# A change to a kernel

A Trainium2 kernel in raw Bass. Each change is traced through the code before it is run; then its result is given, and at the end why.

## The inputs

From the reference program:

~~~python
kernel_name = 'mk_gnn_ffn_d4_gnn_r32_3b1894'
~~~

The reference program's inputs, by name, type and shape:

~~~text
x: float32 [256, 768]
src: int32 [8192]
dst: int32 [8192]
edge_type_34: int32 [8192]
L0_gnn_W1: float32 [768, 6144]
L0_gnn_a_src1: float32 [8, 768]
L0_gnn_a_dst1: float32 [8, 768]
L0_gnn_b1: float32 [6144]
L0_gnn_W2: float32 [6144, 768]
L0_gnn_a_src2: float32 [1, 768]
L0_gnn_a_dst2: float32 [1, 768]
L0_gnn_b2: float32 [768]
L0_ffn_fc1_w: float32 [96, 768]
L0_ffn_fc1_b: float32 [96]
L0_ffn_fc2_w: float32 [768, 96]
L0_ffn_fc2_b: float32 [768]
L0_ffn_gate_pair: float32 [6, 2, 768]
L0_ffn_atom_in_w: float32 [5, 96, 768]
L0_ffn_atom_in_b: float32 [5, 96]
L0_ffn_atom_out_w: float32 [5, 768, 96]
L0_ffn_atom_out_b: float32 [5, 768]
L0_ffn_balance_bias: float32 [6, 2]
L1_gnn_W1: float32 [768, 6144]
L1_gnn_a_src1: float32 [8, 768]
L1_gnn_a_dst1: float32 [8, 768]
L1_gnn_b1: float32 [6144]
L1_gnn_W2: float32 [6144, 768]
L1_gnn_a_src2: float32 [1, 768]
L1_gnn_a_dst2: float32 [1, 768]
L1_gnn_b2: float32 [768]
L1_ffn_W1: float32 [512, 768]
L1_ffn_b1: float32 [512]
L1_ffn_W2: float32 [768, 512]
L1_ffn_b2: float32 [768]
L1_ffn_Wo: float32 [768, 768]
L1_ffn_bo: float32 [768]
L1_ffn_gamma: float32 [768]
L1_ffn_beta: float32 [768]
L2_gnn_W: float32 [768, 768]
L2_gnn_b: float32 [768]
L2_ffn_router_w: float32 [768, 8]
L2_ffn_router_b: float32 [8]
L2_ffn_w1: float32 [8, 768, 64]
L2_ffn_w2: float32 [8, 768, 64]
L2_ffn_w3: float32 [8, 64, 768]
L3_gnn_W_rel: float32 [34, 768, 768]
L3_gnn_W_root: float32 [768, 768]
L3_gnn_b_rgcn: float32 [768]
L3_gnn_W_gcn: float32 [768, 768]
L3_gnn_b_gcn: float32 [768]
L3_ffn_Wr: float32 [768, 8]
L3_ffn_br: float32 [8]
L3_ffn_W1: float32 [8, 768, 96]
L3_ffn_b1: float32 [8, 96]
L3_ffn_W2: float32 [8, 96, 768]
L3_ffn_b2: float32 [8, 768]
L3_ffn_ln_g: float32 [768]
L3_ffn_ln_b: float32 [768]
~~~

## The kernel

This version passes the check below. Parts that the changes do not touch are left out, as marked.

~~~python
from contextlib import ExitStack, contextmanager
import numpy as np
import concourse.bass as bass
from concourse import mybir
FP32 = mybir.dt.float32
BF16 = mybir.dt.bfloat16
FP32R = mybir.dt.float32r
INT32 = mybir.dt.int32
UINT32 = mybir.dt.uint32
ALU = mybir.AluOpType
ACT = mybir.ActivationFunctionType
AX = mybir.AxisListType
P = 128
N = 256
M = N // P
D = 768
K = D // P
# ... lines 18 to 21 left out
HEADS = 8
REL = 34
# ... lines 24 to 30 left out
NCLS, ATOMS, FH = 6, 5, 96
# ... lines 32 to 36 left out
class Steps:
    def __init__(self, eng, sem):
        self.eng, self.sem, self.base, self.n = eng, sem, 0, 0
# ... lines 40 to 44 left out
    def loop(self, first, last, each):
        before = self.n
# ... lines 47 to 51 left out
def gnn_ffn_kernel(nc, t):
    ctx = ExitStack()
    with ctx:
        def sb(name, shape, dt=FP32):
            return ctx.enter_context(nc.sbuf_tensor(name, shape, dt))
        def sem(name):
            return ctx.enter_context(nc.semaphore(name))
# ... lines 59 to 61 left out
        x_sb = sb("x_sb", [P, M, D])
        xT_hi = sb("xT_hi", [P, K, N], FP32R)
        xT_lo = sb("xT_lo", [P, K, N], FP32R)
        h_hi = sb("h_hi", [P, M, D], FP32R)
        h_lo = sb("h_lo", [P, M, D], FP32R)
# ... lines 67 to 69 left out
        h_sb = z_b[:, :, :].rearrange("p (m a) n -> p m (a n)", m=M)
        neg_b = sb("neg_b", [P, K, N])
        xn = neg_b[:, :, :].rearrange("p (m a) n -> p m (a n)", m=M)
# ... lines 73 to 85 left out
        zero = sb("zero", [P, 512], BF16)
# ... lines 87 to 106 left out
        cntT_hi = sb("cntT_hi", [P, M, N], FP32R)
        cntT_lo = sb("cntT_lo", [P, M, N], FP32R)
        dinv = sb("dinv", [P, M])
# ... lines 110 to 119 left out
        mv = sb("mv", [P, M, 2])
        std = sb("std", [P, M])
        rstd = sb("rstd", [P, M])
# ... lines 123 to 132 left out
        rw = sb("rw", [P, K * 8])
        rw_hi = sb("rw_hi", [P, K * 8], FP32R)
        rw_lo = sb("rw_lo", [P, K * 8], FP32R)
# ... lines 136 to 145 left out
        xinv = sb("xinv", [P, M])
# ... lines 147 to 158 left out
        bank = [ctx.enter_context(nc.psum_tensor(f"bank{i}", [P, 512], FP32)) for i in range(8)]
# ... lines 160 to 165 left out
        w_low = [sem("w_low_0"), sem("w_low_1")]
        w_used = sem("w_used")
# ... lines 168 to 179 left out
        e_cntT, e_deg, e_std, e_dinv = sem("e_cntT"), sem("e_deg"), sem("e_std"), sem("e_dinv")
        e_cntT_high, e_cntT_low = sem("e_cntT_high"), sem("e_cntT_low")
        seeded = sem("seeded")
        ln_var, ln_std, ln_xn, ln_t, ln_high, ln_low = [sem("ln_" + s) for s in ("var", "std", "xn", "t", "high", "low")]
# ... lines 184 to 187 left out
        att_mm, z_kept, z_neg, z_exp, elu = sem("att_mm"), sem("z_kept"), sem("z_neg"), sem("z_exp"), sem("elu")
        sum_mm, att2_mm, out_ready = sem("sum_mm"), sem("att2_mm"), sem("out_ready")
        f_mm = [sem(f"ffn{s}_mm") for s in range(4)]
        f_act = [sem(f"ffn{s}_act") for s in range(4)]
# ... lines 192 to 198 stand in the diff
        w_gathered, ld_excess = [sem("w_gathered_0"), sem("w_gathered_1")], sem("ld_excess")
        x_high, x_low = sem("x_high"), sem("x_low")
        stored = sem("stored")
        C_GAT, C_FFN0, C_FFN1, C_GCN2, C_FFN2, C_ROOT, C_REL, C_GCN3, C_FFN3 = (0, 20), 18, 38, 41, 42, 45, 46, 81, 82
        def nth(c):
            return c - 1 if c < C_GAT[1] else c - 3
        NTH_GAT = (0, 18)
        def half_of(c):
            return (c + 1) % 2 if c in (C_FFN0, C_FFN0 + 1) else c % 2
# ... lines 208 to 210 left out
        WHOLE = (P, (3, 3), D)
        def used(c):
            return c + 3
        NCONST = 8
        LD_MID = {1: 16 * 3, 2: 16 * 6, 3: 16 * 11}
        def row_tiles(dram, n):
            return dram.rearrange("(k p) n -> p k n", p=n)
        def flat(ap):
# ... lines 219 to 227 stand in the diff
            return bank[TURNED[i][m][half]][:, 0:3 * P].rearrange("p (k n) -> p k n", k=3)
        SUMMED = [(0, SUM_BANKS[0][1]), (1, SUM_BANKS[1][1]), (0, SUM_BANKS[0][0]), (1, SUM_BANKS[1][0])]
        HT3 = [[flat(ap[0:HID3 + 1, 2 * j:2 * j + 2, :]) for ap in (hid_hi, hid_lo)] for j in range(3)] + \
              [[ap[0:HID3 + 1, 0, 0:512] for ap in (h_hi, h_lo)]]
# ... lines 232 to 234 left out
        REL_BANKS = [[(0, 0, 512, 0), (2, 0, 256, 512)], [(1, 0, 512, 0), (6, 0, 256, 512)]]
# ... lines 236 to 238 left out
        def _(sp):
            sp.dma_start(x_sb[:, :, :], row_tiles(t["x"], P)).then_inc(ld_x, 16)
            for j, name in enumerate(("src", "dst", "edge_type_34")):
                sp.dma_start(edge_i[:, j, :], t[name]).then_inc(ld_edge, 16)
            def load(n, dram, shape=WHOLE):
                rows_, tiles, cols = shape
                even = rows_ - rows_ % 16
                for p in range(2):
                    part = row_tiles(dram, rows_)[:, p * tiles[0]:p * tiles[0] + tiles[p], :]
                    sp.wait_ge(w_high[p], n)
                    sp.wait_ge(w_low[p], n)
                    sp.dma_start(w_in[0:even, p, 0:tiles[p], 0:cols], part[0:even]).then_inc(w_full[p], 16)
                    if even < rows_:
                        sp.dma_start(w_in[even:rows_, p, 0:tiles[p], 0:cols], part[even:rows_]).then_inc(w_row[p], 16)
# ... lines 253 to 286 left out
            sp.dma_start(t["out"][0:P, :], x_sb[:, 0, :]).then_inc(stored, 16)
            for j in range(2):
                sp.wait_ge(out_ready, j + 2)
                sp.dma_start(t["out"][P:N, j * HALF:(j + 1) * HALF], x_sb[:, 1, j * HALF:(j + 1) * HALF]).then_inc(stored, 16)
            sp.wait_ge(stored, 16 * 3)
        @block.gpsimd
        def _(pool):
# ... lines 294 to 296 left out
            pool.memset(zero[:, :], 0.0).then_inc(consts, 1)
            pool.memset(hat[:, :], 1.0).then_inc(w_used, 2)
            pool.memset(first[:, :], 0.0).then_inc(b_taken, 1)
            for p in range(2):
                pool.memset(small[:, p:p + 1], 0.0).then_inc(w_high[p], 1)
                pool.memset(small[:, 2 + p:3 + p], 0.0).then_inc(w_low[p], 1)
# ... lines 303 to 347 left out
            for p in range(2):
                pool.wait_ge(w_high[p], n)
                pool.wait_ge(w_low[p], n)
# ... lines 351 to 354 left out
                if p == 0:
                    pool.wait_ge(e_added, 16 * ET + 16)
                    pool.wait_ge(r_count, REL - 1)
# ... lines 358 to 362 left out
        def _(pe):
            def mm(out, lhsT, rhs, start=True, stop=True, **kw):
                return pe.matmul(out, lhsT, rhs, start=start, stop=stop, **kw)
            def mm3(outs, lhsT, start, stop, **kw):
                for a in range(2):
                    for out, rhs in outs:
                        for b in range(2 - a):
                            last = mm(out, lhsT[a], rhs[b], start and a + b == 0, stop and a == 1, **kw)
                return last
            def part(hi, lo, *idx):
                return hi[idx], lo[idx]
# ... lines 374 to 376 left out
            def chunk(c):
                weights(nth(c))
# ... lines 379 to 382 left out
            def idle(b, n):
                for _ in range(n):
                    mm(bank[b][:, :], zero[:, 0:P], zero[:, :])
            def turn_tile(i, m, n=0):
                idle(TURNED[i][m][0], n)
                pe.wait_ge(ln_xn, 2 * i + m + 1)
                for half in range(2):
                    for k in range(3):
                        last = pe.transpose(bank[TURNED[i][m][half]][:, k * P:(k + 1) * P],
                                            xn[:, m, (3 * half + k) * P:(3 * half + k + 1) * P], ident[:, :])
                    last.then_inc(ln_t, 1)
            def of_tile(i, m):
                def ready(k):
                    if m == 0 and k % 3 == 0:
                        pe.wait_ge(ln_low, 4 * i + k // 3 + 1)
                    if m == 1 and k == 0:
                        pe.wait_ge(ln_low, 4 * i + 4)
                    if m == 0 and k == 4 and i > 0:
                        turn_tile(i, 1)
                return ready
# ... lines 403 to 407 left out
            def pair(mark, before, k):
                if k % 2 == 0:
                    pe.wait_ge(mark, before + k // 2 + 1)
            def nodes(m, banks, lhs, rhs, ready=lambda k: None):
                n = len(lhs)
                for k in range(n):
                    ready(k)
                    last = mm3([(bank[b][:, c0:c1], rhs(k, o, o + c1 - c0)) for (b, c0, c1, o) in banks[m]],
                               lhs[k], k == 0, k == n - 1)
                return last
            def node_tile(hi, lo, m, ks):
                return [(hi[:, k, m * P:(m + 1) * P], lo[:, k, m * P:(m + 1) * P]) for k in range(ks)]
            def of_w(half, rows_=P):
                return lambda k, c0, c1: (w_hi[0:rows_, half, k, c0:c1], w_lo[0:rows_, half, k, c0:c1])
            def of_h(sm, c0, c1):
                return h_hi[:, sm, c0:c1], h_lo[:, sm, c0:c1]
# ... lines 424 to 437 left out
            def gat(layer, between=None):
                c0, n0, b0 = C_GAT[layer], NTH_GAT[layer], layer * HEADS
# ... lines 440 to 457 left out
                def down(h, n, i0, i1):
                    for i in range(i0, i1):
# ... lines 460 to 464 left out
                        last = mm3([(bank[b][:, c0_:c1], of_w(1 - layer)(k, o, o + c1 - c0_)) for (b, c0_, c1, o) in SUM_BANKS[m]],
                                   part(hid_hi, hid_lo, slice(0, P), k, slice(m * P, (m + 1) * P)), False,
                                   False, skip_group_check=True)
                    if i1 == M * K:
                        last.then_inc(w_used, 1)
                def down_last(h, n):
# ... lines 471 to 473 left out
                    for j in range(3):
# ... lines 475 to 477 left out
                        for m, (b, c0_, c1, o) in SUMMED:
# ... lines 479 to 484 left out
                            if b == 1:
                                last.then_inc(w_used, 2)
# ... lines 487 to 518 left out
                if layer == 0:
# ... lines 520 to 523 left out
                    mm(bank[4][0:NCLS, K * 2 * NCLS:(K + 1) * 2 * NCLS], ones[0:2 * NCLS, 0:NCLS], gdiag[:, :]).then_inc(gp_turned, 1)
# ... lines 525 to 528 left out
                for m in range(M):
                    nodes(m, NODE_BANKS, [part(aT_hi, aT_lo, slice(0, P), sm, slice(m * P, (m + 1) * P)) for sm in range(M)],
                          of_h).then_inc(att2_mm, 1)
# ... lines 532 to 536 left out
            def count_batch(b):
# ... lines 538 to 540 left out
                for g in range(G):
                    for m in range(M):
                        last = mm(bank[m][:, 0:N + REL], all_dst[:, b % RING, g, m * P:(m + 1) * P], all_src[:, b % RING, g, :],
                                  False, False, skip_group_check=True)
                last.then_inc(e_used, 1)
            def count(step_of):
# ... lines 547 to 552 left out
                for m, banks in ((0, (5, 6)), (1, (3, 4))):
                    for k in range(K):
                        last = step_of(m, banks, k)
                        if k == K - 1:
                            last.then_inc(*((h_mm, 1) if m == 0 else (w_used, 2)))
# ... lines 558 to 575 left out
            last.then_inc(f_mm[0], 1)
# ... lines 577 to 584 left out
            last.then_inc(w_used, 1)
# ... lines 586 to 590 left out
            mm(bank[5][0:FH + 1, 0:2 * NCLS], ones[0:NCLS, 0:FH + 1], flat(wdiag[:, :, :])).then_inc(f_mm[0], 1)
# ... lines 592 to 595 left out
            nodes(0, NODE_BANKS, [hid0[0]] + [(ZT[0][:, d * P:(d + 1) * P], ZT[1][:, d * P:(d + 1) * P]) for d in range(ATOMS)],
                  of_w(0, FH + 1)).then_inc(f_mm[0], 1)
            pe.wait_ge(e_cntT_low, 1)
            nodes(1, NODE_BANKS, [hid0[1]], of_w(0, FH + 1)).then_inc(w_used, 1)
# ... lines 600 to 614 left out
            chunk(C_FFN1)
            columns(INNER // P, 0, xT_hi, xT_lo, K, 3, (f_mm[1], w_used), of_both(3))
            chunk(C_FFN1 + 1)
            columns(K, 1, hid_hi, hid_lo, INNER // P, 5, (f_mm[1], f_mm[1], w_used), lambda k: pair(f_dve[1], 0, k))
# ... lines 619 to 640 stand in the diff
                               part(xT_hi, xT_lo, slice(0, P), k, slice(m * P, (m + 1) * P)), k == 0, k == K - 1)
                def both(k):
                    ready(k)
                    if m == 0:
                        route_step(k)
                    elif k < 3:
                        route_step(2 * k)
                        last = route_step(2 * k + 1)
# ... lines 649 to 657 stand in the diff
                    last = mm3([(bank[((3, 5), (4, 7))[m][half]][:, :], of_w(half)(k, 0, INNER))],
                               part(xT_hi, xT_lo, slice(0, P), k, slice(m * P, (m + 1) * P)), k == 0, k == K - 1)
# ... lines 660 to 667 stand in the diff
            pe.wait_ge(x_many, 1)
            mm(bank[1][:, 0:2], ones[:, :], many[:, 0:2]).then_inc(x_type, 1)
            for m in range(M):
                idle(2, 4 if m else 0)
                pe.wait_ge(f_dve[2], 2 + m)
                for j in range(2):
                    for k in (2 * j, 2 * j + 1):
                        last = pe.transpose(bank[3 + j][:, (k % 2) * N + m * P:(k % 2) * N + (m + 1) * P],
                                            flat(neg_b[:, 2 * m:2 * m + 2, :])[:, k * P:(k + 1) * P], ident[:, :])
                    if m == 1:
                        last.then_inc(f_mm[2], 1)
            chunk(C_FFN2 + 2)
# ... lines 680 to 686 stand in the diff
                    ready(k)
                    last = mm3([(bank[b][:, c0:c1], of_w(half)(k, o, o + c1 - c0)) for (b, c0, c1, o) in REL_BANKS[m]],
# ... lines 689 to 696 stand in the diff
                    for k in (2 * j, 2 * j + 1):
                        for sm in range(M):
                            for b, h in enumerate(of_h(sm, k * P, (k + 1) * P)):
                                last = mm(bank[3 + j][:, (k % 2) * N:(k % 2 + 1) * N], h, REL_C[half][:, sm, :],
                                          sm + b == 0, sm + b == 2)
                    last.then_inc(r_mm, 1)
            def excess():
                pe.wait_ge(r_count, REL + 1)
# ... lines 705 to 711 left out
            def relation(r, half, following):
                pe.wait_ge(r_low, r * 3 + 3)
                weights(r + nth(C_REL))
                pe.wait_ge(r_acc, r * 2 + 1)
                product(0, node_tile(*REL_T[half], 0, K), half).then_inc(r_out, 1)
                following()
                pe.wait_ge(r_acc, r * 2 + 2)
                product(1, node_tile(*REL_T[half], 1, K), half).then_inc(w_used, 1)
# ... lines 720 to 725 left out
            relation(REL - 2, 0, lambda: mean(REL - 1, 1))
            relation(REL - 1, 1, excess)
            pe.wait_ge(r_low, REL * 3 + 3)
# ... lines 729 to 741 stand in the diff
                for j in range(4):
                    for e in (2 * j, 2 * j + 1):
                        last = pe.transpose(bank[HT3_BANKS[j]][0:HID3 + 1, (e % 2) * N + m * P:(e % 2) * N + (m + 1) * P],
                                            ge[:, m, e, :], ident[:, :])
                    if m == 1:
                        last.then_inc(f_mm[3], 1)
# ... lines 748 to 756 left out
            nodes(0, NODE_BANKS, hidden(0), w_out, hidden_low).then_inc(w_used, 1)
            for j, mark in enumerate((f_mm[3], w_used)):
                nodes(0, [[(6 + j, 0, HALF, j * HALF)]], hidden(1), w_out).then_inc(mark, 1)
        @block.scalar
        def _(act):
# ... lines 762 to 769 left out
            def row_bc(out, dram, mark):
                act.dma_start(out, dram.partition_broadcast(P)).then_inc(mark, 16)
# ... lines 772 to 774 left out
            def load_key(b):
                act.wait_ge(b_same, b)
                act.dma_start(flat(key_row[:, :, :]), key_rows[bass.ds(b, 1), :].rearrange("a n -> (a n)").partition_broadcast(P)).then_inc(ld_key, 16)
# ... lines 778 to 780 left out
            def keep(out, ps, mark, func=ACT.Copy, **kw):
                act.activation(out, ps, func, **kw).then_inc(mark, 1)
            odd_rows = [0, 0]
            def high(n, free, half, shape=WHOLE, parts=(0, 1), loaded=None):
                rows_, tiles, cols = shape
                act.wait_ge(w_used, free)
# ... lines 787 to 792 left out
            def high_chunk(c, parts=(0, 1)):
                high(nth(c), used(c - 2), half_of(c), SHAPES.get(c, WHOLE), parts, nth(c) - (1 if c > C_REL + REL else 0))
            deviations = [0]
            def deviation(*tiles):
                for m in tiles:
                    deviations[0] += 1
                    act.wait_ge(ln_var, deviations[0])
                    keep(std[:, m:m + 1], mv[:, m, 1:2], ln_std, ACT.Sqrt, bias=LN_EPS)
            def evict_tile(i, m):
                for half in range(2):
                    act.wait_ge(ln_t, 4 * i + 2 * m + half + 1)
                    keep(turned_half(xT_hi, m, half), turned_bank(i, m, half), ln_high)
            def tile_by_tile(i):
                for m in range(M):
                    deviation(m)
                    evict_tile(i, m)
# ... lines 809 to 818 left out
            def gat(layer, after):
                c0, n0, b0 = C_GAT[layer], NTH_GAT[layer], layer * HEADS
                def head(h, ahead, first_head=False, last_head=False):
                    u = h + 9 * layer
                    for m in range(0 if layer or not first_head else M, M):
                        if m == 0:
                            act.wait_ge(h_mm, h + (HEADS * layer + 1))
                        else:
                            act.wait_ge(w_used, h * 2 + used(c0))
# ... lines 828 to 833 left out
                    def kept(j):
                        act.wait_ge(att_mm, a + (j + 1))
                        for k in (2 * j, 2 * j + 1):
                            last = act.activation(z_b[:, k, :], bank[(5, 3, 4)[j]][:, (k % 2) * N:(k % 2 + 1) * N], ACT.Identity,
                                                  bias=b1_head[:, k:k + 1])
# ... lines 839 to 871 left out
                for i, (m, (b, c0_, c1, o)) in enumerate(SUMMED):
                    act.wait_ge(*((w_used, used(c0 + 17)) if b == 1 else (sum_mm, 2 * layer + max(i, 1))))
# ... lines 874 to 893 left out
            for b in range(1, ET // G):
# ... lines 895 to 902 left out
                if b == 11:
                    act.wait_ge(w_used, used(0))
# ... lines 905 to 910 left out
            act.dma_start(flat(key_row[:, :, :]), key_rows[0, :].partition_broadcast(P)).then_inc(ld_key, 16)
# ... lines 912 to 919 left out
            act.wait_ge(f_mm[0], 1)
# ... lines 921 to 924 left out
            for a in range(ATOMS):
                keep(hat[0:FH, a * NCLS:(a + 1) * NCLS], bank[6][0:FH, a * NCLS:(a + 1) * NCLS], f_act[0], ACT.Gelu,
                     bias=sbias[0:FH, a + 1:a + 2])
            act.wait_ge(w_used, used(C_FFN0))
            keep(hrow[0:FH, :], bank[4][0:FH, 0:N], f_act[0], ACT.Gelu, bias=sbias[0:FH, 0:1])
            act.wait_ge(f_dve[0], 4)
            keep(ZT[0], zt, f_act[0])
# ... lines 932 to 938 stand in the diff
            tile_by_tile(3)
            row_bc(hbias_bc[:, :], t["L1_ffn_bo"], ld_mid)
            row_bc(gamma_bc[:, :], t["L1_ffn_gamma"], ld_mid)
            row_bc(beta_bc[:, :], t["L1_ffn_beta"], ld_mid)
            row_bc(bias_bc[:, :], t["L2_gnn_b"], ld_bias)
            for c in range(INNER // P):
                act.wait_ge(*((f_mm[1], 1) if c < 2 else (w_used, used(C_FFN1))))
                for out in (z_b, hid_hi):
                    keep(out[:, c, :], bank[3 + c // 2][:, (c % 2) * N:(c % 2 + 1) * N], f_act[1], ACT.Relu,
                         bias=sbias[:, 6 + c:7 + c])
            high_chunk(C_FFN1 + 2)
            for c in range(K):
                act.wait_ge(*((f_mm[1], 2 + c // 2) if c < 4 else (w_used, used(C_FFN1 + 1))))
                for out in (neg_b, xT_hi):
# ... lines 953 to 977 stand in the diff
            act.wait_ge(w_used, used(C_FFN2))
            for m in range(M):
                keep(flat(z_b[:, 2 * m:2 * m + 2, :]), bank[3 + m][:, :], f_act[2], ACT.Silu)
            high_chunk(C_FFN2 + 2)
            for j in range(2):
                act.wait_ge(f_mm[2], 3 + j)
# ... lines 984 to 991 left out
            for m in range(M):
                act.wait_ge(*((f_mm[2], 5) if m == 0 else (w_used, used(C_FFN2 + 2))))
                for (b, c0, c1, o) in NODE_BANKS[m]:
# ... lines 995 to 1003 stand in the diff
                    act.wait_ge(r_count, r + 1)
                    load_counts(r + 2, half)
                high(r + nth(C_REL), r + used(C_REL - 2), half)
# ... lines 1007 to 1014 left out
            for p in range(2):
                act.wait_ge(w_gathered[p], 48)
                high(REL + nth(C_REL), REL + used(C_REL - 2), 0, parts=(p,), loaded=REL + nth(C_REL) - 1)
            for j in range(3):
# ... lines 1019 to 1040 stand in the diff
            for m in range(M):
                act.wait_ge(f_dve[3], 2 + m)
                keep(h_sb[:, m, :], h_sb[:, m, :], f_act[3], ACT.Gelu_apprx_tanh)
            high_chunk(C_FFN3 + 2)
            for j in range(4):
                act.wait_ge(f_mm[3], 3 + j)
# ... lines 1047 to 1049 left out
        def _(dve):
            step = Steps(dve, dve_step)
            add_, mul, mx = ALU.add, ALU.mult, ALU.max
            def tt(out, a, b, op):
                return dve.tensor_tensor(out, a, b, op)
            def ts(out, a, s1, op0, s2=None, op1=None):
                return dve.tensor_scalar(out, a, s1, s2, op0, op1) if op1 is not None else dve.tensor_scalar(out, a, s1, None, op0)
            def dot(out, a, b, acc, op0=mul, op1=add_):
                return dve.tensor_tensor_reduce(out=out, in0=a, in1=b, scale=1.0, scalar=0.0, op0=op0, op1=op1, accum_out=acc)
            def low_of(out, whole, high_, mark):
                tt(out, whole, high_.bitcast(FP32), ALU.subtract).then_inc(mark, 1)
            def low(n, half, shape=WHOLE, parts=(0, 1)):
# ... lines 1062 to 1066 left out
            def low_chunk(c, parts=(0, 1)):
                low(nth(c), half_of(c), SHAPES.get(c, WHOLE), parts)
            moments_taken = [0]
            def moments(buf, m):
# ... lines 1071 to 1073 left out
                dve.bn_aggr(mv[:, m, :], flat(stats[:, m, :, :])).then_inc(ln_var, 1)
                moments_taken[0] += 1
                dve.wait_ge(ln_std, moments_taken[0])
                step(dve.reciprocal(rstd[:, m:m + 1], std[:, m:m + 1]))
            def stats_of(m):
                for j in range(2):
                    last = dve.bn_stats(stats[:, m, j, :], x_sb[:, m, j * HALF:(j + 1) * HALF])
# ... lines 1081 to 1090 stand in the diff
                    low_of(turned_half(xT_lo, m, half), turned_bank(i, m, half), turned_half(xT_hi, m, half), ln_low)
            def biased(bias):
                dve.wait_ge(ld_bias, 16 * (bias + 1))
                for m in range(M):
                    last = tt(x_sb[:, m, :], x_sb[:, m, :], bias_bc[:, :], add_)
                step(last)
            def boundary(i, stream, bias=None, after_first=lambda: None, before_last=lambda: None):
                step(stream(0))
                stats_of(0)
                step(stream(1))
                scaled(0)
                stats_of(1)
                low_tile(i, 0)
                after_first()
                scaled(1)
                before_last()
                low_tile(i, 1)
                if bias is not None:
                    biased(bias)
            def tile_kept(u, m, mark, together=False):
                dve.wait_ge(mark, u * 4 + (m + 3 if together else 2 * m + 2))
# ... lines 1112 to 1150 left out
            def batch_firsts(b):
# ... lines 1152 to 1160 left out
                ts(again[:, :], first[:, :], DUPLICATE, ALU.is_ge).then_inc(b_first, 1)
            def gat(layer):
                c0, n0 = C_GAT[layer], NTH_GAT[layer]
                step(ts(flat(mask[:, :, :]), flat(cnt[:, layer, :, :]), 0.0, ALU.is_equal, NONE, mul))
                def head(h, first_head=False, last_head=False):
# ... lines 1166 to 1171 left out
                    def negative(j):
                        dve.wait_ge(z_kept, a + (j + 1))
                        ts(flat(neg_b[:, 2 * j:2 * j + 2, :]), flat(z_b[:, 2 * j:2 * j + 2, :]), 0.0, ALU.min).then_inc(z_neg, 1)
                    def unit(j):
                        dve.wait_ge(z_exp, a + (j + 1))
                        dve.scalar_tensor_tensor(flat(neg_b[:, 2 * j:2 * j + 2, :]), flat(neg_b[:, 2 * j:2 * j + 2, :]), -1.0,
                                                 flat(z_b[:, 2 * j:2 * j + 2, :]), add_, mx).then_inc(elu, 1)
# ... lines 1179 to 1207 left out
                if layer == 0:
                    dve.wait_ge(ld_gate, 16)
                    step(dot(junk[0:2 * NCLS, :], gp, gp, gnorm[:, 0:1]))
                    ts(gdiag[:, :], ident[0:2 * NCLS, 0:2 * NCLS], gnorm[:, 0:1], mul).then_inc(gp_diag, 1)
# ... lines 1212 to 1214 left out
                def stream(m):
                    dve.wait_ge(att2_mm, 2 * layer + m + 1)
                    return to_stream(m)
# ... lines 1218 to 1231 left out
            dve.scalar_tensor_tensor(key[:, :], key[:, :], float(N), edge_f[:, 1, :], mul, add_).then_inc(key_made, 1)
            low_tile(0, 0)
            low_tile(0, 1)
            ts(edge_f[:, 0, :], edge_f[:, 0, :], -1.0, mul, 1.0, add_).then_inc(e_src, 1)
# ... lines 1236 to 1260 left out
            dve.tensor_copy(rdeg[:, 0, :], bank[0][:, N:N + REL]).then_inc(e_mask, 1)
# ... lines 1262 to 1286 left out
            def squares():
                dve.wait_ge(ln_xn, 2 * 1 + 1)
# ... lines 1289 to 1302 left out
            tt(gate[:, 22:23], gate[:, 20:21], gate[:, 21:22], ALU.subtract).then_inc(f_dve[0], 1)
# ... lines 1304 to 1314 left out
            dve.reciprocal(dinv[:, :], sd[:, :]).then_inc(e_dinv, 1)
            dve.wait_ge(f_act[0], 2 + ATOMS)
            dve.wait_ge(f_mm[0], 2)
# ... lines 1318 to 1323 left out
            dve.wait_ge(f_act[0], 3 + ATOMS)
            dve.memset(hrow[:, 0:NCLS], 0.0).then_inc(f_dve[0], 1)
            dve.wait_ge(f_act[0], 4 + ATOMS)
# ... lines 1327 to 1334 stand in the diff
                return to_stream(m)
            boundary(2, ffn0_out, 1)
            gat(1)
            def plus_beta():
# ... lines 1339 to 1351 stand in the diff
            low_chunk(C_FFN1 + 1, parts=(1,))
            for j in range(2):
                dve.wait_ge(f_act[1], 4 * j + 4)
                low_of(hid_lo[:, 2 * j:2 * j + 2, :], z_b[:, 2 * j:2 * j + 2, :], hid_hi[:, 2 * j:2 * j + 2, :], f_dve[1])
# ... lines 1356 to 1367 left out
            step(tt(many[:, 2:3], many[:, 2:3], many[:, 3:4], add_))
            ts(many[:, 0:1], many[:, 2:3], float(D), mul)
            ts(many[:, 1:2], many[:, 2:3], float(N), mul).then_inc(x_many, 1)
# ... lines 1371 to 1403 stand in the diff
            def first_max(p, o):
                step(dve.tensor_reduce(lg[:, o, :, 0], lg[:, p, :, :], AX.X, mx))
                step(tt(lg[:, o + 1, :, :], lg[:, p, :, :], bc(lg[:, o, :, 0:1]), ALU.is_equal))
                step(tt(lg[:, o + 1, :, :], lg[:, o + 1, :, :], i8, mul))
                step(dve.tensor_reduce(lg[:, o + 2, :, 0], lg[:, o + 1, :, :], AX.X, ALU.min))
                step(tt(lg[:, o + 3, :, :], i8, bc(lg[:, o + 2, :, 0:1]), ALU.is_equal))
            def route(s):
                dve.wait_ge(f_mm[s], s - 1)
# ... lines 1412 to 1414 left out
                tt(lg[:, 1, :, :], lg[:, 0, :, :], bc(lg[:, 15, :, 0:1]), ALU.subtract).then_inc(f_dve[s], 1)
# ... lines 1416 to 1423 left out
            for m, b in enumerate((5, 7)):
                dve.wait_ge(f_act[2], 2 + m)
                dve.wait_ge(*((f_mm[2], 2) if m == 0 else (w_used, used(C_FFN2 + 1))))
# ... lines 1427 to 1429 left out
                tt(hm, hm, lg[:, 7, m, :].unsqueeze(2).to_broadcast([P, EXP2, HID2]), mul).then_inc(f_dve[2], 1)
# ... lines 1431 to 1434 left out
            def counts(half, landed):
                dve.wait_ge(ld_ct[half], landed)
                ts(flat(REL_C[half][:, :, :]), flat(ct[:, half, :, :]), EXACT, ALU.min).then_inc(r_count, 1)
# ... lines 1438 to 1443 left out
            def gated_out(m):
                dve.wait_ge(f_act[2], 7 + 2 * m)
                return dve.scalar_tensor_tensor(x_sb[:, m, :], outb[:, m, :], lg[:, 4, m, 0:1], x_sb[:, m, :], mul, add_)
            step(gated_out(0))
# ... lines 1448 to 1457 stand in the diff
                dve.wait_ge(ld_excess, landed)
                step(ts(flat(prob[:, :, :]), flat(ct[:, 0, :, :]), -EXACT, add_, 0.0, mx))
                tt(REL_C[0][:, :, 0:P], prob[:, :, 0:P], prob[:, :, P:N], add_).then_inc(r_count, 1)
            def summed(u, m):
                dve.wait_ge(*((r_out, u + 1) if m == 0 else (w_used, u + used(C_ROOT))))
            def root(m):
# ... lines 1464 to 1466 left out
                last.then_inc(r_acc, 1)
            def weighted(m, banks, weight):
                for (b, c0, c1, o) in banks:
                    xs = xn[:, m, o:o + c1 - c0]
                    last = dve.scalar_tensor_tensor(xs, bank[b][:, c0:c1], weight, xs, mul, add_)
                return last
            def accumulate(r, m):
                summed(r + 1, m)
                weighted(m, REL_BANKS[m], rinv[:, m, bass.ds(r, 1)]).then_inc(r_acc, 1)
# ... lines 1476 to 1485 left out
            dve.wait_ge(r_acc, 2)
# ... lines 1487 to 1490 left out
            with dve.Fori(1, REL // 2) as i:
                for half in range(2):
                    r = i * 2 + half
                    counts(half, i * 16 + 16)
                    dve.wait_ge(r_acc, r * 2 - 1)
# ... lines 1496 to 1500 left out
            dve.wait_ge(r_acc, REL * 2 - 1)
# ... lines 1502 to 1504 left out
            for j in range(3):
                dve.wait_ge(r_high, REL * 3 + (j + 1))
                low_of(REL_T[0][1][:, 2 * j:2 * j + 2, 0:P], bank[3 + j][:, 0:N].rearrange("p (k n) -> p k n", k=2),
                       REL_T[0][0][:, 2 * j:2 * j + 2, 0:P], r_low)
            accumulate(REL - 1, 1)
            low_chunk(C_GCN3)
# ... lines 1511 to 1523 stand in the diff
            first_max(8, 9)
            step(tt(lg[:, 13, :, 0], lg[:, 4, :, 0], lg[:, 9, :, 0], add_))
            step(dve.reciprocal(lg[:, 13, :, 1], lg[:, 13, :, 0]))
            step(tt(lg[:, 7, :, :], lg[:, 7, :, :], bc(lg[:, 4, :, 0:1]), mul))
# ... lines 1528 to 1531 left out
            for m in range(M):
                dve.wait_ge(*((f_mm[3], 1) if m == 0 else (w_used, used(C_FFN3))))
# ... lines 1534 to 1536 left out
            for m in range(M):
                dve.wait_ge(f_act[3], 2 + m)
                dve.tensor_copy(ge[:, m, :, HID3], lg[:, 14, m, :])
                tt(ge[:, m, :, 0:HID3], h_sb[:, m, :].rearrange("p (e h) -> p e h", e=EXP3),
                   lg[:, 14, m, :].unsqueeze(2).to_broadcast([P, EXP3, HID3]), mul).then_inc(f_dve[3], 1)
# ... lines 1542 to 1546 left out
            dve.wait_ge(w_used, used(C_FFN3 + 1))
            affine_out(0, False).then_inc(out_ready, 1)
            dve.wait_ge(out_ready, 1)
            halves = [slice(j * HALF, (j + 1) * HALF) for j in range(2)]
            for j in range(2):
                dve.wait_ge(*((f_mm[3], 7) if j == 0 else (w_used, used(C_FFN3 + 2))))
                last = dve.bn_stats(stats[:, 1, j, :], bank[6 + j][:, 0:HALF])
            step(last)
            dve.bn_aggr(mv[:, 1, :], flat(stats[:, 1, :, :])).then_inc(ln_var, 1)
# ... lines 1556 to 1563 left out
            for j in range(2):
                dve.scalar_tensor_tensor(x_sb[:, 1, halves[j]], h_sb[:, 1, halves[j]], rstd[:, 1:2], x_sb[:, 1, halves[j]],
                                         mul, add_).then_inc(out_ready, 1)
# ... lines 1567 to 1608 left out
~~~

## The check

Each version is built for the chip and then run in the instruction-level simulator with its race detector on. The run must end, and the outputs must be finite and agree with the reference within bounds. A version can fail by a data race, a semaphore race, a deadlock, NaN or inf, wrong values, a read of memory that it has not written, or a refusal by the build. The simulator fills memory that was never written with NaN and refuses most reads of bytes that still belong to an earlier tile.

## Change 1, to the kernel above

~~~diff
--- before.py
+++ after.py
@@ -192,7 +192,7 @@
         f_dve = [sem(f"ffn{s}_dve") for s in range(4)]
         atoms_kept, atoms_t = sem("atoms_kept"), sem("atoms_t")
         gp_diag, gp_turned, gp_high, gp_low = sem("gp_diag"), sem("gp_turned"), sem("gp_high"), sem("gp_low")
-        g_mm, g_kept, g_high, g_low, g_out = [sem("gcn_" + s) for s in ("mm", "kept", "high", "low", "out")]
+        g_rows, g_high, g_low, g_mm, g_sum_high, g_sum_low, g_out = [sem("gcn_" + s) for s in ("rows", "high", "low", "mm", "sum_high", "sum_low", "out")]
         rw_high, rw_low = sem("rw_high"), sem("rw_low")
         r_count, r_mm, r_high, r_low, r_out, r_acc = [sem("rel_" + s) for s in ("count", "mm", "high", "low", "out", "acc")]
         x_many, x_type, x_rows, x_ready = [sem(s) for s in ("x_many", "x_type", "x_rows", "x_ready")]
@@ -219,9 +219,9 @@
             return ap.rearrange("p a b -> p (a b)")
         NODE_BANKS = [[(3, 0, 512, 0), (5, 0, 256, 512)], [(6, 0, 512, 0), (7, 0, 256, 512)]]
         SUM_BANKS = [[(0, 0, 512, 0), (2, 0, 256, 512)], [(1, 0, 512, 0), (2, 256, 512, 512)]]
-        TURNED = [((2, 3), (1, 4)), ((0, 1), (4, 2)), ((0, 1), (2, 4)), ((0, 1), (2, 4)), ((0, 1), (2, 4)), ((2, 4), (6, 7)),
-                  ((0, 1), (4, 3)), ((4, 7), (1, 6)), ((2, 4), (6, 7))]
-        AGG_BANKS = [[(3, 0, 512, 0), (5, 0, 256, 512)], [(0, 0, 512, 0), (1, 0, 256, 512)]]
+        TURNED = [((2, 3), (1, 4)), ((0, 1), (4, 2)), ((0, 1), (2, 4)), ((0, 1), (2, 4)), ((2, 4), (6, 7)), ((0, 1), (4, 3)), ((1, 4), (6, 7))]
+        AGG_BANKS = [(0, 1, 2), (1, 4, 7)]
+        GCN_BANKS = [NODE_BANKS, [NODE_BANKS[0], [(6, 0, 512, 0), (2, 0, 256, 512)]]]
         def turned_half(buf, m, half):
             return buf[:, 3 * half:3 * half + 3, m * P:(m + 1) * P]
         def turned_bank(i, m, half):
@@ -619,22 +619,29 @@
             chunk(C_FFN1 + 2)
             nodes(0, NODE_BANKS, node_tile(xT_hi, xT_lo, 0, K), of_w(0), lambda k: pair(f_dve[1], 2, k)).then_inc(f_mm[1], 1)
             nodes(1, NODE_BANKS, node_tile(xT_hi, xT_lo, 1, K), of_w(0)).then_inc(w_used, 1)
-            def gcn(s, half, c, i, n):
-                turn_tile(i, 0, n)
-                idle(TURNED[i][1][0], 2)
-                chunk(c)
-                nodes(0, NODE_BANKS, node_tile(xT_hi, xT_lo, 0, K), of_w(half), of_tile(i, 0)).then_inc(g_mm, 1)
-                nodes(1, NODE_BANKS, node_tile(xT_hi, xT_lo, 1, K), of_w(half), of_tile(i, 1)).then_inc(w_used, 1)
+            def gcn(s, c, i, n, fill):
                 pe.wait_ge(e_cntT_low, 1)
+                for b in AGG_BANKS[s]:
+                    mm(bank[b][:, :], zero[:, 0:P], zero[:, :], True, False, skip_group_check=True)
                 for sm in range(M):
-                    idle(AGG_BANKS[1][0][0], 0 if sm else 2)
+                    idle(fill, n[sm])
                     pe.wait_ge(g_low, 2 * s + sm + 1)
-                    for m in range(M):
-                        last = mm3([(bank[b][:, c0:c1], of_h(sm, o, o + c1 - c0)) for (b, c0, c1, o) in AGG_BANKS[m]],
-                                   part(cntT_hi, cntT_lo, slice(0, P), sm, slice(m * P, (m + 1) * P)), sm == 0, sm == M - 1,
-                                   skip_group_check=True)
+                    for j, b in enumerate(AGG_BANKS[s]):
+                        for k in (2 * j, 2 * j + 1):
+                            last = mm3([(bank[b][:, (k % 2) * N:(k % 2 + 1) * N], part(cntT_hi, cntT_lo, slice(0, P), sm))],
+                                       of_h(sm, k * P, (k + 1) * P), False, sm == M - 1, skip_group_check=True)
                         if sm == M - 1:
-                            last.then_inc(g_out, 1)
+                            last.then_inc(g_mm, 1)
+                def first_tile(k):
+                    pair(g_sum_low, 3 * s, k)
+                    if k % 3 == 0:
+                        pe.wait_ge(w_low[k // 3], nth(c) + 1)
+                def second_tile(k):
+                    if k == 4:
+                        turn_tile(i, 0)
+                half = half_of(c)
+                nodes(0, GCN_BANKS[s], node_tile(xT_hi, xT_lo, 0, K), of_w(half), first_tile).then_inc(g_out, 1)
+                nodes(1, GCN_BANKS[s], node_tile(xT_hi, xT_lo, 1, K), of_w(half), second_tile).then_inc(w_used, 1)
             def with_router(s, m, ready):
                 def route_step(k):
                     return mm3([(bank[0][:, m * 8:(m + 1) * 8], part(rw_hi, rw_lo, slice(0, P), slice(k * 8, (k + 1) * 8)))],
@@ -649,9 +656,7 @@
                         if k == 2:
                             last.then_inc(f_mm[s], 1)
                 return both
-            gcn(0, 1, C_GCN2, 4, 3)
-            turn_tile(5, 0, 8)
-            idle(6, 2)
+            gcn(0, C_GCN2, 4, (8, 14), 4)
             def gated(m, half, ready):
                 for k in range(K):
                     ready(k)
@@ -660,8 +665,8 @@
                 return last
             chunk(C_FFN2)
             pe.wait_ge(rw_low, 1)
-            gated(0, 0, with_router(2, 0, of_tile(5, 0)))
-            gated(1, 0, with_router(2, 1, of_tile(5, 1))).then_inc(w_used, 1)
+            gated(0, 0, with_router(2, 0, of_tile(4, 0)))
+            gated(1, 0, with_router(2, 1, of_tile(4, 1))).then_inc(w_used, 1)
             chunk(C_FFN2 + 1)
             gated(0, 1, lambda k: None).then_inc(f_mm[2], 1)
             gated(1, 1, lambda k: None).then_inc(w_used, 1)
@@ -680,7 +685,7 @@
             nodes(0, NODE_BANKS, node_tile(hid_hi, hid_lo, 0, INNER // P), of_w(0), lambda k: pair(f_dve[2], 3, k)).then_inc(f_mm[2], 1)
             nodes(1, NODE_BANKS, node_tile(hid_hi, hid_lo, 1, INNER // P), of_w(0)).then_inc(w_used, 1)
             pe.wait_ge(x_rows, 1)
-            turn_tile(6, 0, 3)
+            turn_tile(5, 0, 3)
             idle(4, 2)
             def product(m, lhs, half, ready=lambda k: None):
                 for k in range(K):
@@ -689,8 +694,8 @@
                                lhs[k], k == 0, k == K - 1)
                 return last
             chunk(C_ROOT)
-            product(0, node_tile(xT_hi, xT_lo, 0, K), 1, of_tile(6, 0)).then_inc(r_out, 1)
-            product(1, node_tile(xT_hi, xT_lo, 1, K), 1, of_tile(6, 1)).then_inc(w_used, 1)
+            product(0, node_tile(xT_hi, xT_lo, 0, K), 1, of_tile(5, 0)).then_inc(r_out, 1)
+            product(1, node_tile(xT_hi, xT_lo, 1, K), 1, of_tile(5, 1)).then_inc(w_used, 1)
             def mean(r, half):
                 pe.wait_ge(r_count, r + 1)
                 for j in range(3):
@@ -729,13 +734,12 @@
             weights(REL + nth(C_REL))
             pe.wait_ge(r_acc, REL * 2 + 1)
             product(0, node_tile(*REL_T[0], 0, K), 0).then_inc(w_used, 1)
-            gcn(1, 1, C_GCN3, 7, 2)
-            turn_tile(8, 0, 8)
-            idle(6, 2)
+            pe.wait_ge(r_acc, REL * 2 + 2)
+            gcn(1, C_GCN3, 6, (6, 0), 3)
             chunk(C_FFN3)
             pe.wait_ge(rw_low, 2)
-            nodes(0, NODE_BANKS, node_tile(xT_hi, xT_lo, 0, K), of_w(0), with_router(3, 0, of_tile(8, 0))).then_inc(f_mm[3], 1)
-            nodes(1, NODE_BANKS, node_tile(xT_hi, xT_lo, 1, K), of_w(0), with_router(3, 1, of_tile(8, 1))).then_inc(w_used, 1)
+            nodes(0, NODE_BANKS, node_tile(xT_hi, xT_lo, 0, K), of_w(0), with_router(3, 0, of_tile(6, 0))).then_inc(f_mm[3], 1)
+            nodes(1, NODE_BANKS, node_tile(xT_hi, xT_lo, 1, K), of_w(0), with_router(3, 1, of_tile(6, 1))).then_inc(w_used, 1)
             idle(4, 8)
             for m in range(M):
                 pe.wait_ge(f_dve[3], 4 + m)
@@ -932,7 +936,9 @@
             act.wait_ge(f_dve[0], 5)
             keep(hid_hi[0:FH + 1, 0, :], hrow, f_act[0])
             act.wait_ge(e_cntT, 1)
-            keep(flat(cntT_hi[:, :, :]), bank[7][:, :], e_cntT_high)
+            act.wait_ge(e_dinv, 1)
+            for sm in range(M):
+                keep(cntT_hi[:, sm, :], bank[7][:, sm * N:(sm + 1) * N], e_cntT_high, scale=dinv[:, sm:sm + 1])
             high(NTH_GAT[1] + 1, used(C_GAT[1] - 2), 1)
             tile_by_tile(2)
             gat(1, lambda: None)
@@ -953,25 +959,29 @@
                     keep(out[:, c, :], bank[5 + c // 2][:, (c % 2) * N:(c % 2 + 1) * N], f_act[1], ACT.Identity,
                          bias=sbias[:, 10 + c:11 + c])
             high_chunk(C_GCN2)
-            def gcn(s, c):
-                act.wait_ge(e_dinv, 1)
-                for m in range(M):
-                    act.wait_ge(*((g_mm, s + 1) if m == 0 else (w_used, used(c))))
-                    for out, mark in ((h_sb, g_kept), (h_hi, g_high)):
-                        for (b, c0, c1, o) in NODE_BANKS[m]:
-                            keep(out[:, m, o:o + c1 - c0], bank[b][:, c0:c1], mark, scale=dinv[:, m:m + 1])
+            def gcn_rows(s, m):
+                act.wait_ge(g_rows, 2 * s + m + 1)
+                keep(h_hi[:, m, :], xn[:, m, :], g_high)
+            def gcn_sums(s):
+                for j, b in enumerate(AGG_BANKS[s]):
+                    act.wait_ge(g_mm, 3 * s + j + 1)
+                    keep(flat(xT_hi[:, 2 * j:2 * j + 2, :]), bank[b][:, :], g_sum_high)
             for m in range(M):
                 deviation(m, m)
-                evict_tile(4, m)
+                gcn_rows(0, m)
+            gcn_sums(0)
             high_chunk(C_FFN2)
             act.dma_start(rw[:, :].rearrange("p (k e) -> p k e", k=K), row_tiles(t["L2_ffn_router_w"], P)).then_inc(ld_mid, 16)
             row_bc(rb[:, :], t["L2_ffn_router_b"], ld_mid)
             row_bc(hbias_bc[:, :], t["L3_gnn_b_rgcn"], ld_mid)
-            gcn(0, C_GCN2)
             act.wait_ge(ld_mid, LD_MID[2])
             keep(rw_hi[:, :], rw[:, :], rw_high)
-            high_chunk(C_FFN2 + 1)
-            tile_by_tile(5)
+            deviation(0)
+            evict_tile(4, 0)
+            high_chunk(C_FFN2 + 1, parts=(0,))
+            deviation(1)
+            evict_tile(4, 1)
+            high_chunk(C_FFN2 + 1, parts=(1,))
             row_bc(bias_bc[:, :], t["L3_gnn_b_gcn"], ld_bias)
             act.wait_ge(f_dve[2], 1)
             keep(lg[:, 2, :, :], lg[:, 1, :, :], f_act[2], ACT.Exp)
@@ -995,9 +1005,9 @@
                     keep(outb[:, m, o:o + c1 - c0], bank[b][:, c0:c1], f_act[2])
                 if m == 0:
                     deviation(0)
-            evict_tile(6, 0)
+            evict_tile(5, 0)
             deviation(1)
-            evict_tile(6, 1)
+            evict_tile(5, 1)
             keep(h_hi[:, :, :], xn[:, :, :], x_high)
             def round_means(r, half, more):
                 if more:
@@ -1019,22 +1029,22 @@
                 act.wait_ge(r_mm, REL * 3 + (j + 1))
                 keep(REL_T[0][0][:, 2 * j:2 * j + 2, 0:P], bank[3 + j][:, 0:N].rearrange("p (k n) -> p k n", k=2), r_high)
             high_chunk(C_GCN3)
-            evict_tile(7, 0)
-            evict_tile(7, 1)
+            gcn_rows(1, 0)
+            gcn_rows(1, 1)
+            gcn_sums(1)
             act.dma_start(rw[:, :].rearrange("p (k e) -> p k e", k=K), row_tiles(t["L3_ffn_Wr"], P)).then_inc(ld_mid, 16)
             row_bc(rb[:, :], t["L3_ffn_br"], ld_mid)
             row_bc(hbias_bc[:, :], t["L3_ffn_b1"], ld_mid)
             row_bc(gamma_bc[:, :], t["L3_ffn_ln_g"], ld_mid)
             row_bc(beta_bc[:, :], t["L3_ffn_ln_b"], ld_mid)
             high_chunk(C_FFN3)
-            gcn(1, C_GCN3)
             act.wait_ge(ld_mid, LD_MID[3])
             keep(rw_hi[:, :], rw[:, :], rw_high)
             deviation(0)
-            evict_tile(8, 0)
+            evict_tile(6, 0)
+            high_chunk(C_FFN3 + 1, parts=(0,))
             deviation(1)
-            high_chunk(C_FFN3 + 1, parts=(0,))
-            evict_tile(8, 1)
+            evict_tile(6, 1)
             high_chunk(C_FFN3 + 1, parts=(1,))
             act.wait_ge(f_dve[3], 1)
             keep(lg[:, 2, :, :], lg[:, 1, :, :], f_act[3], ACT.Exp)
@@ -1081,10 +1091,10 @@
                 step(last)
                 dve.bn_aggr(mv[:, m, :], flat(stats[:, m, :, :])).then_inc(ln_var, 1)
                 moments_taken[0] += 1
-            def scaled(m, before=0):
+            def scaled(m, before=0, mark=ln_xn):
                 dve.wait_ge(ln_std, moments_taken[0] - before)
                 step(dve.reciprocal(rstd[:, m:m + 1], std[:, m:m + 1]))
-                ts(xn[:, m, :], x_sb[:, m, :], mv[:, m, 0:1], ALU.subtract, rstd[:, m:m + 1], mul).then_inc(ln_xn, 1)
+                ts(xn[:, m, :], x_sb[:, m, :], mv[:, m, 0:1], ALU.subtract, rstd[:, m:m + 1], mul).then_inc(mark, 1)
             def low_tile(i, m):
                 for half in range(2):
                     dve.wait_ge(ln_high, 4 * i + 2 * m + half + 1)
@@ -1327,8 +1337,12 @@
             low_of(ZT[1], zt, ZT[0], f_dve[0])
             dve.wait_ge(f_act[0], 5 + ATOMS)
             low_of(hid_lo[0:FH + 1, 0, :], hrow, hid_hi[0:FH + 1, 0, :], f_dve[0])
-            dve.wait_ge(e_cntT_high, 1)
-            low_of(flat(cntT_lo[:, :, :]), bank[7][:, :], flat(cntT_hi[:, :, :]), e_cntT_low)
+            dve.wait_ge(e_cntT_high, 2)
+            dve.wait_ge(e_dinv, 1)
+            for sm in range(M):
+                last = dve.scalar_tensor_tensor(cntT_lo[:, sm, :], bank[7][:, sm * N:(sm + 1) * N], dinv[:, sm:sm + 1],
+                                                cntT_hi[:, sm, :].bitcast(FP32), mul, ALU.subtract)
+            last.then_inc(e_cntT_low, 1)
             low(NTH_GAT[1] + 1, 1)
             def ffn0_out(m):
                 dve.wait_ge(*((f_mm[0], 3) if m == 0 else (w_used, used(C_FFN0 + 1))))
@@ -1339,13 +1353,14 @@
                 for m in range(M):
                     last = tt(x_sb[:, m, :], x_sb[:, m, :], beta_bc[:, :], add_)
                 step(last)
-            def affine_out(m, bias):
+            def affine_out(m, bias, meanwhile=lambda: None):
                 for (b, c0, c1, o) in NODE_BANKS[m]:
                     if bias:
                         last = tt(h_sb[:, m, o:o + c1 - c0], bank[b][:, c0:c1], hbias_bc[:, o:o + c1 - c0], add_)
                     else:
                         last = dve.tensor_copy(h_sb[:, m, o:o + c1 - c0], bank[b][:, c0:c1])
                 step(last)
+                meanwhile()
                 moments(h_sb, m)
                 step(dve.scalar_tensor_tensor(h_sb[:, m, :], h_sb[:, m, :], mv[:, m, 0:1], gamma_bc[:, :], ALU.subtract, mul))
                 return dve.scalar_tensor_tensor(x_sb[:, m, :], h_sb[:, m, :], rstd[:, m:m + 1], x_sb[:, m, :], mul, add_)
@@ -1371,33 +1386,46 @@
             for j in range(3):
                 dve.wait_ge(f_act[1], 8 + 4 * j + 4)
                 low_of(xT_lo[:, 2 * j:2 * j + 2, :], neg_b[:, 2 * j:2 * j + 2, :], xT_hi[:, 2 * j:2 * j + 2, :], f_dve[1])
-            low_chunk(C_GCN2)
+            def gcn_rows_low(s, m):
+                dve.wait_ge(g_high, 2 * s + m + 1)
+                low_of(h_lo[:, m, :], xn[:, m, :], h_hi[:, m, :], g_low)
+            def gcn_sums_low(s):
+                for j, b in enumerate(AGG_BANKS[s]):
+                    dve.wait_ge(g_sum_high, 3 * s + j + 1)
+                    low_of(flat(xT_lo[:, 2 * j:2 * j + 2, :]), bank[b][:, :], flat(xT_hi[:, 2 * j:2 * j + 2, :]), g_sum_low)
+            def router_low(s):
+                dve.wait_ge(rw_high, s + 1)
+                low_of(rw_lo[:, :], rw[:, :], rw_hi[:, :], rw_low)
+            low_chunk(C_GCN2, parts=(0,))
             for m in range(M):
                 dve.wait_ge(*((f_mm[1], 4) if m == 0 else (w_used, used(C_FFN1 + 2))))
-                step(affine_out(m, True))
+                step(affine_out(m, True, (lambda: None) if m == 0 else (lambda: gcn_rows_low(0, 0))))
                 stats_of(m)
-                scaled(m)
-                low_tile(4, m)
+                scaled(m, mark=g_rows)
+            gcn_rows_low(0, 1)
+            gcn_sums_low(0)
+            low_chunk(C_GCN2, parts=(1,))
             biased(2)
-            def gcn_low(s):
-                for m in range(M):
-                    dve.wait_ge(g_kept, 4 * s + 2 * m + 2)
-                    dve.wait_ge(g_high, 4 * s + 2 * m + 2)
-                    low_of(h_lo[:, m, :], h_sb[:, m, :], h_hi[:, m, :], g_low)
-                dve.wait_ge(rw_high, s + 1)
-                low_of(rw_lo[:, :], rw[:, :], rw_hi[:, :], rw_low)
-            def gcn_out(s, before_last=lambda: None):
+            def gcn_out(s, c, between):
+                i = 4 + 2 * s
                 def stream(m):
-                    dve.wait_ge(g_out, 2 * s + m + 1)
-                    for (b, c0, c1, o) in AGG_BANKS[m]:
+                    dve.wait_ge(*((g_out, s + 1) if m == 0 else (w_used, used(c))))
+                    for (b, c0, c1, o) in GCN_BANKS[s][m]:
                         xs = x_sb[:, m, o:o + c1 - c0]
                         last = dve.scalar_tensor_tensor(xs, bank[b][:, c0:c1], dinv[:, m:m + 1], xs, mul, add_)
                     return last
-                boundary(5 + 3 * s, stream, before_last=before_last)
-            dve.wait_ge(e_dinv, 1)
-            low_chunk(C_FFN2)
-            gcn_low(0)
-            gcn_out(0)
+                step(stream(0))
+                stats_of(0)
+                scaled(0)
+                low_tile(i, 0)
+                between()
+                step(stream(1))
+                stats_of(1)
+                scaled(1)
+                low_tile(i, 1)
+            low_chunk(C_FFN2, parts=(0,))
+            router_low(0)
+            gcn_out(0, C_GCN2, lambda: low_chunk(C_FFN2, parts=(1,)))
             def bc(ap):
                 return ap.to_broadcast([P, M, 8])
             i8 = iota8[:, :].unsqueeze(1).to_broadcast([P, M, 8])
@@ -1448,10 +1476,10 @@
             stats_of(0)
             scaled(0)
             step(gated_out(1))
-            low_tile(6, 0)
+            low_tile(5, 0)
             stats_of(1)
             scaled(1)
-            low_tile(6, 1)
+            low_tile(5, 1)
             dve.wait_ge(x_high, 1)
             low_of(h_lo[:, :, :], xn[:, :, :], h_hi[:, :, :], x_low)
             def excess(landed):
@@ -1511,13 +1539,14 @@
             dve.wait_ge(r_acc, REL * 2 + 2)
             dve.wait_ge(w_used, used(C_REL + REL))
             for m in range(M):
-                weighted(m, REL_BANKS[0], xinv[:, m:m + 1]).then_inc(ln_xn, 1)
-            low_tile(7, 0)
-            low_tile(7, 1)
+                weighted(m, REL_BANKS[0], xinv[:, m:m + 1]).then_inc(g_rows, 1)
+            gcn_rows_low(1, 0)
+            gcn_rows_low(1, 1)
+            gcn_sums_low(1)
             low_chunk(C_FFN3)
-            gcn_low(1)
-            gcn_out(1, lambda: low_chunk(C_FFN3 + 1, parts=(0,)))
-            low_chunk(C_FFN3 + 1, parts=(1,))
+            router_low(1)
+            gcn_out(1, C_GCN3, lambda: None)
+            low_chunk(C_FFN3 + 1)
             route(3)
             first_max(3, 4)
             step(dve.scalar_tensor_tensor(lg[:, 8, :, :], lg[:, 7, :, :], -2.0, lg[:, 3, :, :], mul, add_))
~~~

### Trace

1. Hunks in order.
 - Semaphores: `g_kept` is removed; `g_rows`, `g_sum_high`, `g_sum_low` are added.
 - Banks: `TURNED` shrinks to 7 entries, `AGG_BANKS` becomes `[(0,1,2),(1,4,7)]`, `GCN_BANKS` is new.
 - PE: `gcn` sums neighbours first, then multiplies by weights. Tile indices move 5→4, 6→5, 8→6. A `r_acc` wait precedes the second `gcn`.
 - Act: `cntT_hi` is scaled by `dinv`; `gcn_rows` and `gcn_sums` are new; chunk rounding is reordered.
 - DVE: `scaled` gains `mark`, `cntT_lo` uses `scalar_tensor_tensor`, `affine_out` gains `meanwhile`. The low-part helpers and the `g_rows` marks in the relation tail are new, and `gcn_out` is rewritten.

2. Algebra. Before, each source row was scaled by `dinv` after the weights, then contracted with `cntT`. Now `cntT[:, sm, :]` has the source on its partition and takes `dinv[:, sm:sm+1]`. With `lhsT = of_h(sm, k*P, (k+1)*P)` and `rhs = cntT[:, sm]`, each output is [128 features, 256 nodes], the layout of `xT[:, k, :]`. `nodes` then multiplies by W and `stream` scales by destination `dinv[:, m]`. The two forms are equal.

3. Accumulation flags. Each aggregation bank holds two 256-column groups. The bank is first written by a zero matmul with start True over all 512 columns, so every bit is set over zero data, and all later matmuls use False. No second clear falls inside the bank. `mm3` takes hi·hi, hi·lo, lo·hi. Stop is reached only at `sm == 1`.

4. `cntT` production. Act waits `e_cntT` 1 and `e_dinv` 1. Could the latter deadlock? `dve.reciprocal(dinv...).then_inc(e_dinv, 1)` stands ahead of the DVE steps that bring `f_dve[0]` to 5, which act has already awaited. Act then adds two `e_cntT_high` increments and DVE waits for 2, so bank 7 is never read by both at once. The DVE instruction has one PSUM input, one SBUF input and a [P,1] scalar. PE waits `e_cntT_low` 1 before `nodes(1)` reuses bank 7.

5. Row handshake, s=0. DVE's `scaled(0, mark=g_rows)` gives 1; act's `gcn_rows(0,0)` gives `g_high` 1. In `affine_out(1)`, `gcn_rows_low(0,0)` waits for 1 and gives `g_low` 1. Does act sit on something later? Its order is deviation 0 twice, rows 0, deviation 1 twice, rows 1. DVE reaches `moments(h_sb,1)` after `meanwhile`, so act finds its `ln_var`. Tile 1 gives 2, 2, 2. For s=1 the values are 3 and 4, from the two `weighted(...).then_inc(g_rows, 1)`.

6. `ln_xn` counts. Defaulted `scaled` calls give 8 through i=3. `gcn_out(0)` brings 9 and 10, matching `2*4+m+1`; the gated stream gives 11, 12; `gcn_out(1)` gives 13, 14. `ln_t`, `ln_high` and `ln_low` follow the same i. `4 + 2*s` gives 4 and 6.

7. Sums. `g_mm` reaches 1, 2, 3; act waits `3*s+j+1`; DVE waits the same on `g_sum_high`; PE waits `g_sum_low` at k=0, 2, 4 for 1, 2, 3 (then 4, 5, 6). Act writes all columns of `xT_hi[:, 2j:2j+2]`. Its earlier PE readers precede the `g_mm` matmul, and MATMULs complete in program order according to the Trainium skill's TensorE page.

8. Weight waits. `pe.wait_ge(w_low[k // 3], nth(c) + 1)` replaces `chunk(c)`. The body of `weights` is left out. `load(n)` waits for `w_low[p] >= n` and the memset gives the initial 1, so one increment per chunk makes chunk n complete at n+1. For 41 this is 39, for 81 it is 79. `half_of` gives 1 for both, as the removed literal did. Tiles k=0..2 are part 0 and 3..5 part 1.

9. Cycle check, s=0. DVE lowers GCN2 part 1 after `gcn_sums_low(0)`. Act's `high_chunk(C_FFN2)` may wait for the load which needs that, but act has finished `gcn_sums(0)` first, and DVE needs only those. PE's part 1 wait is then met. DVE `stream(0)` waits `g_out` 1; its stats release act's `deviation(0)`; `scaled(0)` releases `turn_tile(4,0)` inside `nodes(1)` at k=4; act evicts; `w_used` 44 follows `nodes(1)`. Act's FFN2+1 part 0 waits used(41)=44, and its load needs FFN2 part 0 low, already made. FFN2 part 1 is lowered in `between()`, whose high part precedes. No cycle closes. At s=1, GCN3 and FFN3 are lowered whole before `gcn_out`, so the same chain holds.

10. Banks, s=0. Aggregation uses 0,1,2, last holding turned tiles of i=3; DVE finished those before `f_dve[1]` reached the values PE waited for. Filler bank 4 was read before `f_dve[1]` 2. `nodes(0)` takes 3,5 and `nodes(1)` 6,7, whose `affine_out` reads precede `g_low`. `turn_tile(4,0)` takes 2,4: bank 2's readers ended at `g_sum_low` 3. Tile 1 goes to 6,7 after `ln_xn` 10, past `stream(1)`'s reads. Gated output in bank 4 follows `ln_low` 18.

11. Banks, s=1. Aggregation uses 1,4,7. Bank 1 is read by the last `accumulate(REL-1, 1)`; `r_acc` totals 2 + 68 = 70 and PE waits `REL*2+2` = 70. Banks 3,4,5 are free by `r_low` 105. Bank 7 was freed through `f_act[2]` and the i=5 stream. `nodes(1)` uses 6 and 2; `weighted` reads 0,2 before `g_low`. The turns use (1,4), after `g_sum_low` 6, then (6,7), after `ln_xn` 14. The router's bank 0 was likewise read before `g_low`.

12. SBUF reuse. `evict_tile(4,0)` overwrites columns 0:128 of `xT_hi` while `nodes(1)` reads 128:256; `nodes(0)` finished ahead of the transposes. `xn` is rewritten by `gcn_out` only after DVE awaited `g_high`. `h_hi` at s=1 is rewritten after `w_used` shows chunk 80 done, hence after the relation means. The `hbias_bc` reload follows `gcn_sums(0)`, past the DVE reads of it. The `bias_bc` reload follows `evict_tile(4,1)`, past `biased(2)`. `rw` for L3 is written after `router_low(0)`.

13. Weighing. The riskiest new access is the zero matmul into bank 1 at s=1 beside DVE's final accumulation; `pe.wait_ge(r_acc, REL * 2 + 2)` closes it. The remaining exposure is in hidden bodies such as `weights`. No printed line leads to a fault, so the forecast is a pass.

Verdict before the run: it passes the check (chance of passing: 86 in 100).

### Result

The version passed the check. It also gave the right result on a Trainium2 chip.

## Why change 1 passed

A near version failed with a data race:

~~~text
PsumBankConflict: PSUM bank conflict (core 0): PE WRITE(bank1) and the earlier DVE READ(bank1) both use PSUM bank 1, partitions 0-31, and nothing orders them: the earlier instruction is DVE instruction #1543 and engine PE is only synchronized with DVE instructions through #1542.
[cut]
~~~

From that version to this one:

~~~diff
--- before.py
+++ after.py
@@ -735,4 +735,5 @@
             pe.wait_ge(r_acc, REL * 2 + 1)
             product(0, node_tile(*REL_T[0], 0, K), 0).then_inc(w_used, 1)
+            pe.wait_ge(r_acc, REL * 2 + 2)
             gcn(1, C_GCN3, 6, (6, 0), 3)
             chunk(C_FFN3)
~~~

The riskiest place is the handover from the last relation product to the second `gcn`. `AGG_BANKS[1]` is `(1, 4, 7)`, and the PE opens each bank with a zero matmul before any `g_low` wait. Bank 1 is also the first bank of `REL_BANKS[1]`, which DVE reads in `accumulate(REL - 1, 1)`.

The wait on `REL * 2 + 1` = 69 covers only `accumulate(REL - 1, 0)`. The two roots and 68 accumulations bring `r_acc` to 70, and `pe.wait_ge(r_acc, REL * 2 + 2)` waits for exactly that. Its increment sits on the bank 6 read that ends the same `weighted` call, after the bank 1 read.

The near version lacks only this line. Its message names a PE write to bank 1 against DVE #1543, with the PE synchronized through #1542. Likely #1542 is the last `low_of` before it, covered by `r_low` at 105, and #1543 is the bank 1 read. The message gives the fault as same bank, same partitions, unordered. The Trainium skill's PSUM page says such a collision raises a hardware error. The near version was not run on a chip.

Bank 0, with the excess product, is outside `(1, 4, 7)`; bank 2, its other bank, is rewritten only after `g_low`.

The trace in hindsight. Step 11 decided it: the final accumulation reads bank 1, `r_acc` totals 2 + 68 = 70, and the PE waits for 70. Step 13 named that same access as the riskiest, and the near version's message confirms it. Recounted: `nth(41) + 1` = 39, `nth(81) + 1` = 79, `r_low` 34 * 3 + 3 = 105, `used(41)` = 44, and `ln_xn` reaches 10, 12 and 14 as steps 6, 10 and 11 say. Step 8 inferred the weight count without the left-out bodies of `weights`, `high` and `low`; the pass bears it out for the simulated run. The cycle doubt of step 9 is settled too, since the run ended. The chip result shows right values there.

To carry over. When a rewritten stage opens its PSUM banks with an early clearing matmul, check for each bank that the PE has waited for the last DVE or ScalarE read of that bank, counting the semaphore to that exact read.
